# A change to a kernel

A Trainium2 kernel in raw Bass. Each change is traced through the code before it is run; then its result is given, and at the end why.

## The inputs

From the reference program:

~~~python
kernel_name = 'mk_adj_preln_d4_adj_r2_574c8e'
~~~

The reference program's inputs, by name, type and shape:

~~~text
x: float32 [4096, 128]
adj: float32 [4096, 4096]
L0_gnn_W: float32 [128, 128]
L0_gnn_a: float32 [64]
L1_gnn_W_self: float32 [128, 128]
L1_gnn_W_neigh: float32 [128, 128]
L2_gnn_W_msg: float32 [128, 128]
L2_gnn_b_msg: float32 [128]
L2_gnn_W_ih: float32 [384, 128]
L2_gnn_W_hh: float32 [384, 128]
L2_gnn_b_ih: float32 [384]
L2_gnn_b_hh: float32 [384]
L3_gnn_embed: float32 [128, 128]
L3_gnn_layer: float32 [256, 128]
L3_gnn_embed_bias: float32 [128]
L3_gnn_layer_bias: float32 [128]
~~~

## The kernel

This version passes the check below. Parts that the changes do not touch are left out, as marked.

~~~python
import concourse.bass as bass
from concourse import mybir
from contextlib import ExitStack
P = 128
N = 4096
D = 128
NT = N // P
TG = 4
NG = NT // TG
GW = TG * P
HEADS = 4
HD = D // HEADS
SPLIT = 1024.0
EPS_LN = 1e-5
EPS_BALL = 1e-7
MAX_TANH = 1.0 - 1e-6
SERIES_BELOW = 0.25
WIDE_SPREAD = 8.0
PIECE_T = NT // 2
PIECE = PIECE_T * P
NPIECE = 2 * NT
NBUF = 3
DVE_PART = PIECE // 2
ONE_FP8 = float(0x38)
PIECES_STATS, PIECES_PROJ, PIECES_SPLIT, PIECES_MAIN = 1, 1, 1, 5
PIECES_WEIGHTS = 2
FIRST_SPLIT = NG * (PIECES_STATS + PIECES_PROJ) + PIECES_WEIGHTS
FIRST_MAIN = FIRST_SPLIT + NG * PIECES_SPLIT
HI = D + HEADS + 1
LO = D + HEADS
OPW = HI + LO
CHUNKS = N // GW
TURNS_START, TURNS_ROWS, TURNS_MASK, TURNS_LOGITS, TURNS_OUT, TURNS_OPERAND = 3, 11, 3, 3, 4, 7
TURNS_HEAD = 4 + TURNS_LOGITS * CHUNKS + 5 + TURNS_OUT * CHUNKS + 1
TURNS_TILE = TURNS_MASK * CHUNKS + HEADS * TURNS_HEAD
TURN_ROWS = TURNS_START
TURN_ATTEND = TURN_ROWS + TURNS_ROWS * NT
TURN_OPERAND = TURN_ATTEND + TURNS_TILE * NT
TURN_END = TURN_OPERAND + TURNS_OPERAND * NT
MASKED = 1e9
M_SELF, M_NEIGH, M_MSG, M_HR, M_HZ, M_HN, M_EMB, M_TOP, M_BOT = range(9)
NM = 9
M_IH = NM
N_RAW = (NM + 3) * D
R_EMB, R_LAY = 0, D
R_COL = 2 * D
N_ROWS = R_COL + 8
W_TOP = 4096.0
def build_graph_stack(nc, x_rows, adj_pieces, proj, consts0, matrices, vectors, p1_rows, out_rows):
    fp32, fp16, u8, u32 = mybir.dt.float32, mybir.dt.float16, mybir.dt.uint8, mybir.dt.uint32
    fp8 = mybir.dt.float8e4
    ALU = mybir.AluOpType
    ACT = mybir.ActivationFunctionType
    AX = mybir.AxisListType
    import math
    SCALE = 1.0 / math.sqrt(HD)
    with ExitStack() as ctx:
        def sb(name, shape, dt):
            return ctx.enter_context(nc.sbuf_tensor(name, shape, dt))
        def sem(name):
            return ctx.enter_context(nc.semaphore(name))
        adj = sb("adj", [P, NT, NT, P], u8)
        x = sb("x", [P, NT, D], fp32)
        hs_a = sb("hs_a", [P, NT, 2, D], fp16)
        region_op = sb("region_op", [P, NT * OPW], fp16)
        region_st = sb("region_st", [P, NBUF * PIECE], fp32)
        ident = sb("ident", [P, D], fp32)
        ident16 = sb("ident16", [P, D], fp16)
        rowbuf = sb("rowbuf", [P, TG * HI], fp32)
# ... lines 70 to 83 left out
        E0 = 3 * D + 3 * HEADS
        xn_early = early[:, E0:E0 + 2 * GW].rearrange("p (b t d) -> p b t d", b=2, t=TG)
        hT_early = early[:, E0 + 2 * GW:E0 + 4 * GW].rearrange("p (b n) -> p b n", b=2)
        stage = region_st[:].rearrange("p (b n) -> p b n", b=NBUF)
        numden = rowbuf[:].rearrange("p (t c) -> p t c", c=HI)
        xn = rowbuf[:, 0:GW].rearrange("p (t d) -> p t d", d=D)
        at = [0]
        def take_words(n):
            at[0] += n
            return region_st[:, at[0] - n:at[0]]
# ... lines 94 to 98 left out
        def work():
            return take_words(GW)
        aT16, msgT, rT, zT, dT, row16, h3T16, z_rows = [work() for _ in range(8)]
        raw0 = ((NPIECE - 1) % NBUF + 1) * PIECE
        raw = region_st[:, raw0:raw0 + N_RAW].rearrange("p (m d) -> p m d", d=D)
        magnitude = region_st[:, raw0 + N_RAW:raw0 + N_RAW + NM * D].rearrange("p (m d) -> p m d", d=D)
        aT16 = aT16.bitcast(fp16).rearrange("p (a n) -> p a n", a=2)
# ... lines 106 to 115 left out
        def col4(i):
            return scr[:, 4 * i:4 * i + 4]
        def tiles(v):
            return v.rearrange("p (t d) -> p t d", d=D)
        def tile(v, t):
            return v[:, t * D:(t + 1) * D]
# ... lines 122 to 125 left out
        Z_ONLY, H_ONLY, BOTH = (0, 1), (1, 2), (0, 2)
        def pair(i, part):
            return scr[:, 4 * (i + part[0]):4 * (i + part[1])]
# ... lines 129 to 153 left out
        acc = ctx.enter_context(nc.psum_tensor("acc", [P, 8, GW], fp32))
        agg = acc[:, 0:2, :]
        bank = [acc[:, i, :] for i in range(8)]
        tr16 = bank[2].bitcast(fp16).rearrange("p (a n) -> p a n", a=2)
        S = {n: sem(n) for n in (
            "x_in", "proj_in", "c0_in", "c1_in", "c2_in", "landed", "conv_v", "conv_s",
            "consts_set", "dve_step", "act_step", "pool_step",
            "ve_ready", "rs_ready", "st_free", "wa_full", "wa_done", "xn0_ready", "tr0_full", "hT0_ready", "xp_full", "xp_read",
            "ext_ready", "extall_ready", "shift_ready", "w_ready", "whi_ready", "wlo_ready", "y_ready", "hi0_ready", "op0_ready",
# ... lines 163 to 167 left out
            "nrmh_ready", "nrme_ready", "nrmz_ready", "sqe_ready", "sqz_ready", "ln_in", "ln_out", "th_in", "th_out", "tha_in", "tha_out",
            "z_ready", "coef_ready", "zs_ready", "bhi_ready", "norms_full", "ssa_ready", "ssc_ready", "p2_full", "v_ready",
            "x4_ready", "out_done")}
        landing = [sem(f"landing{b}") for b in range(NBUF)]
        block = ctx.enter_context(nc.Block())
        def tile_of(g, t):
            return bass.ds(g * TG + t, 1)
        def group_of(g):
            return bass.ds(g * TG, TG)
        class Steps:
            def __init__(self, eng, s):
                self.eng, self.s, self.base, self.g, self.per, self.k = eng, s, 0, 0, 0, 0
            def loop(self, g, per):
                self.g, self.per, self.k = g, per, 0
            def end(self, trips):
                assert self.k == self.per, (self.k, self.per)
                self.base += trips * self.per
                self.g, self.per, self.k = 0, 0, 0
            def step(self, ins):
                ins.then_inc(self.s, 1)
                self.k += 1
                if not self.per:
                    self.base, self.k = self.base + 1, 0
            def settle(self):
                self.eng.wait_ge(self.s, self.base + self.g * self.per + self.k)
            def link(self, ins):
                self.step(ins)
                self.settle()
        @block.sync
        def _(sp):
            sp.dma_start(x[:], x_rows).then_inc(S["x_in"], 16)
            sp.dma_start(pw, proj).then_inc(S["proj_in"], 16)
            sp.dma_start(ident[:], consts0).then_inc(S["c0_in"], 16)
            for n in range(NBUF):
                sp.dma_start(stage[:, n, :], adj_pieces[n]).then_inc(landing[n], 16)
            sp.wait_ge(landing[0], 16)
            sp.sem_inc(S["landed"], 1)
            def relay_and_refill(r, n_of, b):
                nxt = (b + 1) % NBUF
                sp.wait_ge(landing[nxt], 16 * r + (32 if nxt == 0 else 16))
                sp.sem_inc(S["landed"], 1)
                sp.wait_ge(S["conv_v"], n_of + 1)
                sp.wait_ge(S["conv_s"], n_of + 1)
                sp.dma_start(stage[:, b, :], adj_pieces[bass.ds(n_of + NBUF, 1)].rearrange("a p n -> p (a n)")
                             if not isinstance(n_of, int) else adj_pieces[n_of + NBUF]).then_inc(landing[b], 16)
            rounds = (NPIECE - NBUF) // NBUF
            with sp.Fori(0, rounds) as r:
                for b in range(NBUF):
                    relay_and_refill(r, r * NBUF + b, b)
            for n in range(rounds * NBUF, NPIECE - NBUF):
                relay_and_refill(n // NBUF, n, n % NBUF)
            for n in range(NPIECE - NBUF + 1, NPIECE):
                sp.wait_ge(landing[n % NBUF], 16 * (n // NBUF + 1))
                sp.sem_inc(S["landed"], 1)
            sp.wait_ge(S["conv_v"], NPIECE - 1)
            sp.wait_ge(S["conv_s"], NPIECE - 1)
            sp.dma_start(raw.rearrange("p m d -> p (m d)"), matrices).then_inc(S["c1_in"], 16)
            sp.wait_ge(S["conv_v"], NPIECE)
            sp.wait_ge(S["conv_s"], NPIECE)
            sp.dma_start(vec, vectors).then_inc(S["c2_in"], 16)
            sp.wait_ge(S["flag_ready"], 1)
            general = sp.value_load(flag, min_val=0, max_val=1)
            with sp.If(general > 0):
                sp.wait_ge(S["c1_in"], 16)
                sp.wait_ge(S["c2_in"], 16)
                sp.dma_start(x[:], x_rows).then_inc(S["gen_in"], 16)
                sp.dma_start(gw, proj).then_inc(S["gen_in"], 16)
# ... lines 235 to 247 left out
            def fetch_p1(g):
                buf = p1_in[:, bass.ds(g % 2 * GW, GW)] if not isinstance(g, int) else p1_in[:, g % 2 * GW:(g % 2 + 1) * GW]
                sp.dma_start(tiles(buf), p1_rows[:, group_of(g), :]).then_inc(S["p1_in"], 16)
            def store(g):
                sp.wait_ge(S["x4_ready"], g + 1)
                sp.dma_start(out_rows[:, group_of(g), :], x[:, group_of(g), :]).then_inc(S["out_done"], 16)
# ... lines 254 to 264 left out
        def _(dve):
            v = nc.vector
            me = Steps(dve, S["dve_step"])
            def copy(dst, src):
                return v.tensor_scalar(dst, src, 1.0, None, ALU.mult)
            def convert(n):
                dve.wait_ge(S["landed"], n + 1)
                adj_flat = adj[:].rearrange("p i j n -> p (i j n)")
                src = region_st[:, bass.ds((n % NBUF) * PIECE, DVE_PART)]
                v.tensor_scalar(adj_flat[:, bass.ds(n * PIECE, DVE_PART)], src, ONE_FP8, None, ALU.mult).then_inc(S["conv_v"], 1)
            def anchor():
                v.memset(small[:, 50:51], 0.0)
            def statistics(g):
                anchor()
                for t in range(TG):
                    me.step(v.bn_stats(st[:, t, :], x[:, tile_of(g, t), :].rearrange("p a d -> p (a d)")))
                me.settle()
                anchor()
                for t in range(TG):
                    me.step(v.bn_aggr(mv[:, t, :], st[:, t, :]))
                me.settle()
                me.step(copy(mean[:, group_of(g)].rearrange("p (t a) -> p t a", a=1), mv[:, :, 0:1]))
                v.tensor_scalar(rs[:, group_of(g)].rearrange("p (t a) -> p t a", a=1), mv[:, :, 1:2], EPS_LN,
                                1.0 / SPLIT ** 2, ALU.add, ALU.mult).then_inc(S["ve_ready"], 1)
            def normalised(g, dst, steps=True):
                for t in range(TG):
                    last = v.tensor_scalar(dst(t), x[:, tile_of(g, t), :].rearrange("p a d -> p (a d)"),
                                           mean[:, tile_of(g, t)],
                                           rs[:, tile_of(g, t)], ALU.subtract, ALU.mult)
                    if steps and t < TG - 1:
                        me.step(last)
                return last
# ... lines 297 to 301 left out
            v.memset(small[:, 49:50], 0.0).then_inc(S["consts_set"], 1)
            dve.wait_ge(S["proj_in"], 16)
            me.step(copy(pwa[:, 0:D], pw[:, 0:D]))
            me.step(v.tensor_tensor_reduce(out=junk, in0=pw[:, D:2 * D], in1=pw[:, D:2 * D], scale=1.0, scalar=0.0,
                                           op0=ALU.mult, op1=ALU.add, accum_out=ext[:, 8:9]))
            dve.wait_ge(S["wa_full"], 1)
            copy(pwa[:, D:D + HEADS], bank[4][:, 0:HEADS]).then_inc(S["wa_done"], 1)
            dve.wait_ge(S["x_in"], 16)
            with dve.Fori(0, NG) as g:
                me.loop(g, 2 * TG + 1)
                statistics(g)
                convert(g)
            me.end(NG)
            dve.wait_ge(S["rs_ready"], NG)
            def early_rows(g):
                normalised(g, lambda t: xn_early[:, bass.ds(g % 2, 1), t, :].rearrange("p a d -> p (a d)")
                           if not isinstance(g, int) else xn_early[:, g % 2, t, :], steps=False).then_inc(S["xn0_ready"], 1)
            early_rows(0)
            with dve.Fori(1, NG) as g:
                convert(g + NG * PIECES_STATS - 1)
                dve.wait_ge(S["tr0_full"], g)
                early_rows(g)
            convert(NG * (PIECES_STATS + PIECES_PROJ) - 1)
            dve.wait_ge(S["xp_read"], NG)
            me.step(v.tensor_reduce(ext[:, 0:4], w[:].rearrange("p t h -> p h t"), AX.X, ALU.max))
            me.link(v.tensor_reduce(ext[:, 4:8], w[:].rearrange("p t h -> p h t"), AX.X, ALU.min))
            v.tensor_scalar(ext[:, 4:8], ext[:, 4:8], -1.0, None, ALU.mult).then_inc(S["ext_ready"], 1)
            convert(FIRST_SPLIT - 2)
            dve.wait_ge(S["extall_ready"], 1)
            me.link(v.tensor_tensor(rden[:, 0:4], extall[:, 0:4], extall[:, 4:8], ALU.add))
            me.link(v.tensor_reduce(wide, rden[:, 0:4], AX.X, ALU.max))
            me.link(v.tensor_scalar(wide, wide, WIDE_SPREAD / SCALE, None, ALU.is_gt))
            me.link(v.tensor_scalar(rden[:, 4:5], extall[:, 8:9], (60000.0 / SPLIT) ** 2 / D, None, ALU.is_gt))
            me.step(v.tensor_tensor(wide, wide, rden[:, 4:5], ALU.max))
            v.tensor_scalar(shift, extall[:, 0:4], -SCALE, math.log(SPLIT), ALU.mult, ALU.add).then_inc(S["shift_ready"], 1)
            convert(FIRST_SPLIT - 1)
            dve.wait_ge(S["w_ready"], HEADS)
            me.step(v.memset(op0[:, :, D + HEADS:HI], 1.0))
            dve.wait_ge(S["whi_ready"], 1)
            v.tensor_tensor(op0[:, :, HI + D:OPW], w[:], op0[:, :, D:D + HEADS], ALU.subtract).then_inc(S["wlo_ready"], 1)
            with dve.Fori(0, NG) as g:
                y = xp[:, group_of(g), :]
                yh = y.rearrange("p t (h d) -> p (t h) d", d=HD)
                wb = w[:, group_of(g), :].rearrange("p t h -> p (t h)")
                wb = wb.rearrange("p (c a) -> p c a", a=1).to_broadcast([P, TG * HEADS, HD])
                v.tensor_tensor(yh, yh, wb, ALU.mult).then_inc(S["y_ready"], 1)
                convert(g + FIRST_SPLIT)
                dve.wait_ge(S["y_ready"], g + 1)
                dve.wait_ge(S["hi0_ready"], g + 1)
                v.tensor_tensor(op0[:, group_of(g), HI:HI + D], y, op0[:, group_of(g), 0:D],
                                ALU.subtract).then_inc(S["op0_ready"], 1)
            def attend(g, n, prev):
                last = isinstance(g, int) and g == NG - 1
                for i in range(NPIECE - n if last else 3):
                    convert(n + i)
                    if i == 1 and prev is not None:
                        low_operand(prev, 0, xn, hs_a)
                if last:
                    dve.wait_ge(S["c1_in"], 16)
                    me.link(v.tensor_scalar(magnitude.bitcast(u32), raw[:, 0:NM, :].bitcast(u32), 0x7FFFFFFF, None, ALU.bitwise_and))
                    v.tensor_reduce(top, magnitude, AX.X, ALU.max).then_inc(S["top_ready"], 1)
                dve.wait_ge(S["acc_full"], (g + 1) * TG)
                sums = acc[:, bass.ds(g % 2 * TG, TG), :] if not isinstance(g, int) else acc[:, g % 2 * TG:(g % 2 + 1) * TG, :]
                me.step(v.tensor_scalar(deg[:, group_of(g)].rearrange("p (t a) -> p t a", a=1), sums[:, :, D + HEADS:HI],
                                        1.0, None, ALU.mult))
                me.link(v.tensor_scalar(rden.rearrange("p (t h) -> p t h", h=HEADS), sums[:, :, D:D + HEADS],
                                        1e-12, None, ALU.max))
                me.link(v.reciprocal(rden, rden))
                num = sums[:, :, 0:D].rearrange("p t (h d) -> p t h d", d=HD)
                rb = rden.rearrange("p (t h a) -> p t h a", h=HEADS, a=1).to_broadcast([P, TG, HEADS, HD])
                v.tensor_tensor(xn.rearrange("p t (h d) -> p t h d", d=HD), num, rb, ALU.mult).then_inc(S["acc_read"], 1)
                if not last:
                    convert(n + 3)
                dve.wait_ge(S["acc_read"], g + 1)
                me.link(v.tensor_tensor(x[:, group_of(g), :], x[:, group_of(g), :], xn, ALU.add))
                statistics(g)
                if not last:
                    convert(n + 4)
                high_operand(g, 0, xn)
                if last:
                    low_operand(g, 0, xn, hs_a)
            def high_operand(g, count, xnew):
                dve.wait_ge(S["rs_ready"], g + NG + count + 1)
                normalised(g, lambda t: xnew[:, t, :]).then_inc(S["xnew_ready"], 1)
            def low_operand(g, count, xnew, hs):
                dve.wait_ge(S["hi_ready"], g + count + 1)
                dve.wait_ge(S["xnew_ready"], g + count + 1)
                v.scalar_tensor_tensor(hs[:, group_of(g), 1, :], xnew, 0.0, hs[:, group_of(g), 0, :],
                                       ALU.max, ALU.subtract).then_inc(S["hs_ready"], 1)
                dve.wait_ge(S["hs_ready"], g + count + 1)
            attend(0, FIRST_MAIN, None)
            with dve.Fori(1, NG - 1) as g:
                me.loop(g - 1, 4 + 2 * TG + 1 + TG - 1)
                attend(g, g * PIECES_MAIN + FIRST_MAIN, g - 1)
            me.end(NG - 2)
            attend(NG - 1, (NG - 1) * PIECES_MAIN + FIRST_MAIN, NG - 2)
            def general_attention():
                turn = S["turn"]
                def row_of(v3, i):
                    return v3[:, bass.ds(i, 1), :].rearrange("p a d -> p (a d)")
                def tile_statistics(i, at, scale):
                    dve.wait_ge(turn, at)
                    anchor()
                    v.bn_stats(gst, row_of(x, i)).then_inc(turn, 1)
                    dve.wait_ge(turn, at + 1)
                    anchor()
                    v.bn_aggr(gmv, gst).then_inc(turn, 1)
                    dve.wait_ge(turn, at + 2)
                    v.tensor_scalar(grs, gmv[:, 1:2], EPS_LN, scale, ALU.add, ALU.mult).then_inc(turn, 1)
                    dve.wait_ge(turn, at + 4)
                    v.tensor_scalar(gxn, row_of(x, i), gmv[:, 0:1], grs, ALU.subtract, ALU.mult).then_inc(turn, 1)
# ... lines 413 to 513 left out
            def low_aggregate(g, count):
                dve.wait_ge(S["aThi_ready"], g + count + 1)
                src = agg[:, bass.ds((g + count) % 2, 1), :].rearrange("p a n -> p (a n)")
                v.scalar_tensor_tensor(aT16[:, 1, :], src, 1.0 / SPLIT, aT16[:, 0, :], ALU.mult,
                                       ALU.subtract).then_inc(S["aT_ready"], 1)
# ... lines 519 to 533 left out
            C = col4
            def artanh_start(part):
                nrm, (clipped, floored) = pair(NE_Z, part), (pair(CL, part), pair(NRM, part))
                me.step(v.tensor_scalar(floored, nrm, EPS_BALL, None, ALU.max))
                v.tensor_scalar(clipped, nrm, EPS_BALL, MAX_TANH, ALU.max, ALU.min).then_inc(S["ln_in"], 1)
            def artanh_series(part, count):
                clipped, square, series = pair(CL, part), pair(PP, part), pair(SER, part)
                dve.wait_ge(S["ln_in"], count)
                me.link(v.tensor_tensor(square, clipped, clipped, ALU.mult))
                me.step(v.reciprocal(pair(KAP, part), pair(NRM, part)))
                me.link(v.tensor_scalar(series, square, 1.0 / 11, None, ALU.mult))
                for k in (9, 7, 5, 3):
                    me.link(v.scalar_tensor_tensor(series, series, 1.0 / k, square, ALU.add, ALU.mult))
                me.step(v.scalar_tensor_tensor(series, series, 1.0, clipped, ALU.add, ALU.mult))
                me.step(v.tensor_scalar(pair(MASK, part), clipped, SERIES_BELOW, None, ALU.is_lt))
            def artanh_finish(part, count):
                series, at = pair(SER, part), pair(AT, part)
                dve.wait_ge(S["ln_out"], count)
                me.link(v.tensor_tensor(at, pair(LNP, part), pair(LNM, part), ALU.subtract))
                me.link(v.scalar_tensor_tensor(series, at, -0.5, series, ALU.mult, ALU.add))
                me.link(v.tensor_tensor(series, series, pair(MASK, part), ALU.mult))
                me.link(v.scalar_tensor_tensor(at, at, 0.5, series, ALU.mult, ALU.add))
                me.link(v.tensor_tensor(pair(KAP, part), at, pair(KAP, part), ALU.mult))
            def dots(e_tiles, bias, scale):
                for t in range(TG):
                    me.step(v.tensor_tensor_reduce(out=tile(dve_junk, t), in0=e_tiles(t), in1=bias, scale=scale,
                                                   scalar=0.0, op0=ALU.mult, op1=ALU.add, accum_out=C(DOT)[:, t:t + 1]))
            def exp_argument(kappa):
                me.link(v.tensor_tensor(C(N2), C(NE_E), kappa, ALU.mult))
                v.tensor_scalar(C(N2), C(N2), EPS_BALL, None, ALU.max).then_inc(S["th_in"], 1)
# ... lines 564 to 580 left out
            def ball_rows(e_tiles, bias):
                for t in range(TG):
                    me.step(v.tensor_scalar(tile(z_rows, t), e_tiles(t), C(CA)[:, t:t + 1], None, ALU.mult))
                me.settle()
                for t in range(TG):
                    last = v.scalar_tensor_tensor(tile(z_rows, t), bias, C(CB)[:, t:t + 1], tile(z_rows, t), ALU.mult, ALU.add)
                    if t < TG - 1:
                        me.step(last)
                last.then_inc(S["z_ready"], 1)
            def layer2(a, b, c):
                A, B, E = a is not None, b is not None, c is not None
# ... lines 592 to 656 left out
            def layer3(a, b):
                A, B = a is not None, b is not None
                def vrow(t):
                    return tile(dT, t)
# ... lines 661 to 712 left out
        def _(pool):
            q = nc.gpsimd
            def power(dst, src, half):
                return q.tensor_tensor(dst, src, half, ALU.pow)
            pool.wait_ge(S["consts_set"], 1)
            def inverse_deviation(g, count):
                pool.wait_ge(S["ve_ready"], g + count + 1)
                power(rs[:, group_of(g)], rs[:, group_of(g)], mhalf).then_inc(S["rs_ready"], 1)
            with pool.Fori(0, NG) as g:
                inverse_deviation(g, 0)
            pool.wait_ge(S["ext_ready"], 1)
            q.partition_all_reduce(extall, ext, P, bass.bass_isa.ReduceOp.max).then_inc(S["extall_ready"], 1)
            with pool.Fori(0, NG - 1) as g:
                inverse_deviation(g, NG)
            pool.wait_ge(S["top_ready"], 1)
            q.partition_all_reduce(topall, top, P, bass.bass_isa.ReduceOp.max).then_inc(S["topall_ready"], 1)
            inverse_deviation(NG - 1, NG)
            pool.wait_ge(S["flag_ready"], 1)
            general = pool.value_load(flag, min_val=0, max_val=1)
            with pool.If(general > 0):
                for first, per in ((TURN_ROWS, TURNS_ROWS), (TURN_OPERAND, TURNS_OPERAND)):
                    with pool.Fori(0, NT) as i:
                        pool.wait_ge(S["turn"], i * per + (first + 3))
                        power(grs, grs, mhalf[:, 0:1]).then_inc(S["turn"], 1)
                pool.wait_ge(S["turn"], TURN_END + 1)
            with pool.Fori(0, NG) as g:
                inverse_deviation(g, 2 * NG)
            def norm_h(g):
                pool.wait_ge(S["ssh_ready"], g + 1)
                power(col4(NE_H), col4(SSH), phalf).then_inc(S["nrmh_ready"], 1)
            def norm_e(g, count):
                pool.wait_ge(S["sqe_ready"], g + count + 1)
                power(col4(NE_E), col4(SSE), phalf).then_inc(S["nrme_ready"], 1)
            def norm_z(g):
                pool.wait_ge(S["sqz_ready"], g + 1)
                power(col4(NE_Z), col4(SSZ), phalf).then_inc(S["nrmz_ready"], 1)
            inverse_deviation(0, 3 * NG)
            with pool.Fori(1, NG) as g:
                norm_h(g - 1)
                norm_e(g - 1, 0)
                inverse_deviation(g, 3 * NG)
                norm_z(g - 1)
            norm_h(NG - 1)
            norm_e(NG - 1, 0)
            norm_z(NG - 1)
            def norms_3(g):
                pool.wait_ge(S["ssa_ready"], g + 1)
                power(col4(NE_H), col4(SSA), phalf).then_inc(S["nrmh_ready"], 1)
                pool.wait_ge(S["ssc_ready"], g + 1)
                power(col4(NE_Z), col4(SSC), phalf).then_inc(S["nrmz_ready"], 1)
            norms_3(0)
            with pool.Fori(1, NG) as g:
                norm_e(g - 1, NG)
                norms_3(g)
            norm_e(NG - 1, NG)
        @block.scalar
        def _(act):
            a = nc.scalar
            def convert(n):
                act.wait_ge(S["landed"], n + 1)
                adj_flat = adj[:].rearrange("p i j n -> p (i j n)")
                a.activation(adj_flat[:, bass.ds(n * PIECE + DVE_PART, PIECE - DVE_PART)],
                             region_st[:, bass.ds((n % NBUF) * PIECE + DVE_PART, PIECE - DVE_PART)], ACT.Copy,
                             scale=ONE_FP8).then_inc(S["conv_s"], 1)
            def relu_rows_T(g):
                act.wait_ge(S["tr0_full"], g + 1)
                dst = hT_early[:, bass.ds(g % 2, 1), :].rearrange("p a n -> p (a n)") if not isinstance(g, int) else hT_early[:, g % 2, :]
                a.activation(dst, bank[4], ACT.Relu, scale=1.0 / SPLIT).then_inc(S["hT0_ready"], 1)
            def projections(g):
                act.wait_ge(S["xp_full"], g + 1)
                for half in range(2):
                    b = bank[5 + half][:, 0:2 * (D + HEADS)].rearrange("p (t c) -> p t c", c=D + HEADS)
                    a.activation(xp[:, bass.ds(g * TG + 2 * half, 2), :], b[:, :, 0:D], ACT.Copy)
                    last = a.activation(w[:, bass.ds(g * TG + 2 * half, 2), :], b[:, :, D:D + HEADS], ACT.Copy)
                last.then_inc(S["xp_read"], 1)
            with act.Fori(0, NG) as g:
                convert(g)
            relu_rows_T(0)
            with act.Fori(1, NG) as g:
                convert(g + NG * PIECES_STATS - 1)
                relu_rows_T(g)
                projections(g - 1)
            projections(NG - 1)
            convert(NG * (PIECES_STATS + PIECES_PROJ) - 1)
            convert(FIRST_SPLIT - 2)
            act.wait_ge(S["shift_ready"], 1)
            for h in range(HEADS):
                wh = w[:, :, h:h + 1].rearrange("p t a -> p (t a)")
                a.activation(wh, wh, ACT.Exp, bias=shift[:, h:h + 1], scale=SCALE).then_inc(S["w_ready"], 1)
            act.wait_ge(S["w_ready"], HEADS)
            a.copy(op0[:, :, D:D + HEADS], w[:]).then_inc(S["whi_ready"], 1)
            convert(FIRST_SPLIT - 1)
            with act.Fori(0, NG) as g:
                act.wait_ge(S["y_ready"], g + 1)
                a.copy(op0[:, group_of(g), 0:D], xp[:, group_of(g), :]).then_inc(S["hi0_ready"], 1)
                convert(g + FIRST_SPLIT)
            def high_part(g, cnt, src, hs, func):
                act.wait_ge(S["xnew_ready"], g + cnt + 1)
                a.activation(hs[:, group_of(g), 0, :], src, func).then_inc(S["hi_ready"], 1)
            convert(FIRST_MAIN)
            with act.Fori(0, NG - 1) as g:
                for i in range(1, PIECES_MAIN):
                    convert(g * PIECES_MAIN + (FIRST_MAIN + i))
                convert(g * PIECES_MAIN + (FIRST_MAIN + PIECES_MAIN))
                high_part(g, 0, xn, hs_a, ACT.Relu)
            for n in range(FIRST_MAIN + (NG - 1) * PIECES_MAIN + 1, NPIECE):
                convert(n)
            high_part(NG - 1, 0, xn, hs_a, ACT.Relu)
            def own_rows_T(g, cnt):
                act.wait_ge(S["pre_tr"], g + cnt + 1)
                a.activation(hT16, tr16, ACT.Copy).then_inc(S["pre_hT"], 1)
            def high_aggregate(g, cnt, square):
                act.wait_ge(S["agg_full"], g + cnt + 1)
                src = agg[:, bass.ds((g + cnt) % 2, 1), :].rearrange("p a n -> p (a n)")
                if square:
                    a.activation(msgT, src, ACT.Square, scale=1.0 / SPLIT)
                a.activation(aT16[:, 0, :], src, ACT.Copy, scale=1.0 / SPLIT).then_inc(S["aThi_ready"], 1)
            def square_sums(src, sums, scale=1.0):
                for t in range(TG):
                    last = a.activation(tile(junk8, t), src(t), ACT.Square, scale=scale, accum_out=sums[:, t:t + 1])
                return last
            def logarithms(part, n):
                act.wait_ge(S["ln_in"], n)
                a.activation(pair(LNP, part), pair(CL, part), ACT.Ln, bias=1.0)
                a.activation(pair(LNM, part), pair(CL, part), ACT.Ln, bias=1.0, scale=-1.0).then_inc(S["ln_out"], 1)
            def tanh_of(n):
                act.wait_ge(S["th_in"], n)
                a.activation(col4(TH), col4(N2), ACT.Tanh).then_inc(S["th_out"], 1)
# ... lines 841 to 853 left out
            def layer2(s, b, c):
                A, B, E = s is not None, b is not None, c is not None
# ... lines 856 to 909 left out
            def layer3(c, b):
                A, B = c is not None, b is not None
# ... lines 912 to 928 left out
        def _(pe):
            mm = nc.tensor.matmul
            adj8 = adj[:].bitcast(fp8)
            def transposes(src, dst):
                for t in range(TG):
                    last = nc.tensor.transpose(dst[:, t * D:(t + 1) * D], src(t), ident[:])
                return last
            def per_tile(srcT, weights, dst):
                for t in range(TG):
                    last = mm(dst[:, t * D:(t + 1) * D], srcT[:, t * D:(t + 1) * D], weights, start=True, stop=True)
                return last
# ... lines 940 to 954 left out
            pe.wait_ge(S["wlo_ready"], 1)
            def attend(it, jts):
                for jt in jts:
                    mm(bank[it % (2 * TG)][:, 0:HI], adj8[:, it, jt, :], op0[:, jt, 0:HI], start=(jt == 0), stop=False)
                    last = mm(bank[it % (2 * TG)][:, 0:LO], adj8[:, it, jt, :], op0[:, jt, HI:OPW], start=False,
                              stop=(jt == NT - 1))
                return last
            def tile_is_in(it):
                pe.wait_ge(S["conv_v"], 2 * (it + 1))
                pe.wait_ge(S["conv_s"], 2 * (it + 1))
            for g in range(NG):
                pe.wait_ge(S["op0_ready"], g + 1)
                for it in range(2 * TG):
# ... lines 968 to 972 left out
            for it in range(2 * TG, NT):
                tile_is_in(it)
                if it % TG == 0:
                    pe.wait_ge(S["acc_read"], it // TG - 1)
                attend(it, range(NT)).then_inc(S["acc_full"], 1)
            def split_transposes(src):
                for part in range(2):
                    for t in range(TG):
                        last = nc.tensor.transpose(tr16[:, part, t * D:(t + 1) * D], src(part, t), ident16[:])
                return last
            def rows_times(srcT, m, dst):
                for t in range(TG):
                    for part, other in ((0, 0), (0, 1), (1, 0)):
                        last = mm(tile(dst, t), srcT[:, part, t * D:(t + 1) * D], w16[:, other, m, :],
                                  start=(part + other == 0), stop=(part == 1))
                return last
            def matrix_times(m, srcT, dst, stop=True):
                for other, part in ((0, 0), (0, 1), (1, 0)):
                    last = mm(dst, w16[:, other, m, :], srcT[:, part, :], start=(part + other == 0), stop=(stop and other == 1))
                return last
            def own_transposes(s):
                c = s % NG
                if s == 0:
                    pe.wait_ge(S["w16_ready"], 1)
                hs = hs_a if s < NG else hs_b
                split_transposes(lambda part, t: hs[:, c * TG + t, part, :]).then_inc(S["pre_tr"], 1)
            def own_self(s):
                pe.wait_ge(S["pre_hT"], s + 1)
                if s:
                    pe.wait_ge(S["xnew_ready"], s + NG)
                else:
                    pe.wait_ge(S["w16_ready"], 1)
                rows_times(hT16, M_SELF, bank[4]).then_inc(S["l1_self"], 1)
            def neighbours(s):
                pe.wait_ge(S["aT_ready"], s + 1)
                rows_times(aT16, M_NEIGH, bank[3]).then_inc(S["l1_neigh"], 1)
            def hidden_gates(s):
                pe.wait_ge(S["pre_hT"], s + 1)
                if s > NG:
                    pe.wait_ge(S["rz_ready"], s - NG)
                    pe.wait_ge(S["x3_ready"], s - NG)
                    if s > NG + 1:
                        pe.wait_ge(S["p1_ready"], s - NG - 1)
                else:
                    pe.wait_ge(S["hs_ready"], 2 * NG)
                matrix_times(M_HR, hT16, bank[4], stop=False)
                matrix_times(M_HZ, hT16, bank[5], stop=False)
                matrix_times(M_HN, hT16, bank[7])
            def message(s):
                pe.wait_ge(S["aT_ready"], s + 1)
                if s > NG:
                    pe.wait_ge(S["t_ready"], s - NG)
                matrix_times(M_MSG, aT16, bank[6]).then_inc(S["msg_full"], 1)
            def message_gates(s):
                pe.wait_ge(S["msg_ready"], s - NG + 1)
                mm(bank[4], tile(w_ih, 0), msgT, start=False, stop=True)
                mm(bank[5], tile(w_ih, 1), msgT, start=False, stop=True)
                mm(bank[6], tile(w_ih, 2), msgT, start=True, stop=True).then_inc(S["gates_full"], 1)
            def update_back(s):
                pe.wait_ge(S["u_ready"], s - NG + 1)
                for t in range(TG):
                    last = nc.tensor.transpose(tile(bank[7], t), tile(zT, t), ident[:])
                last.then_inc(S["uT_full"], 1)
            def new_transposes(s):
                pe.wait_ge(S["row16_ready"], s - NG + 1)
                split_transposes(lambda part, t: row16[:, part, t, :]).then_inc(S["h3_tr"], 1)
            def embed(s):
                pe.wait_ge(S["h3T_ready"], s - NG + 1)
                if s > NG:
                    pe.wait_ge(S["z_ready"], s - NG)
                rows_times(h3T16, M_EMB, bank[3]).then_inc(S["emb_full"], 1)
            def own_part(s):
                if s > NG:
                    pe.wait_ge(S["p1_ready"], s - NG)
                if s + 1 < 2 * NG:
                    pe.wait_ge(S["rz_ready"], s - NG + 2)
                rows_times(h3T16, M_TOP, bank[4]).then_inc(S["top_full"], 1)
            def norms(s):
                pe.wait_ge(S["aT_ready"], s + 1)
                for t in range(TG):
                    last = mm(bank[5][:, t:t + 1], tile(msgT, t), ones_col, start=True, stop=True)
                last.then_inc(S["norms_full"], 1)
            def bottom(s):
                pe.wait_ge(S["aT_ready"], s + 1)
                if s == 2 * NG:
                    pe.wait_ge(S["z_ready"], NG)
                rows_times(aT16, M_BOT, bank[3]).then_inc(S["p2_full"], 1)
# ... lines 1060 to 1065 left out
            FIRST, SECOND, THIRD = 2 * NG, 2 * NG + 1, 2 * NG + 2
# ... lines 1067 to 1069 left out
            def aggregate(s, first, end):
                layer, c = s // NG + 1, s % NG
                hs = hs_b if layer == 2 else hs_a
                if s >= 2 and first == 0:
                    pe.wait_ge(S["aT_ready"], s - 1)
                dst = agg[:, s % 2, :].rearrange("p (a b) -> p a b", a=TG)
                for k in range(first, end):
                    jt, part = k // 2, k % 2
                    if s == THIRD and k in after_first:
                        after_first[k](FIRST)
                    if s == THIRD and k in after_second:
                        after_second[k](SECOND)
                    if s == 1 and k in both_zero:
                        both_zero[k](0)
                    if k and s not in (0, 1, SECOND, THIRD) and k in after[(s - 1) // NG + 1]:
                        after[(s - 1) // NG + 1][k](s - 1)
                    if k in late and NG <= s - 2 < 2 * NG - 1:
                        late[k](s - 2)
                    if k in back and NG <= s - 1 < 2 * NG - 1:
                        back[k](s - 1)
                    if s and k in own[layer]:
                        own[layer][k](s)
                    if (c == 0 or s == SECOND) and jt % TG == 0 and part == 0:
                        pe.wait_ge(S["hs_ready"], (layer - 1) * NG + jt // TG + 1)
                    last = mm(dst, hs[:, jt, part, :], adj8[:, c * TG:(c + 1) * TG, jt, :],
                              start=(k == 0), stop=(k == 2 * NT - 1))
                if end == 2 * NT:
                    last.then_inc(S["agg_full"], 1)
            aggregate(0, 0, 36)
            pe.wait_ge(S["acc_read"], NG)
            pe.wait_ge(S["odd_ready"], 1)
            mm(bank[4][0:1, 0:1], odd, ones_col, start=True, stop=True).then_inc(S["odd_sum"], 1)
# ... lines 1102 to 1158 left out
def kernel(**inputs):
# ... lines 1160 to 1184 left out
    args = [nc.dram_tensor(k, a.shape, _mybir.dt.from_np(a.dtype), kind="ExternalInput").ap() for k, a in arrays.items()]
    p1 = nc.dram_tensor("p1_rows", (P, NT, D), _mybir.dt.float32, kind="Internal").ap()
    out = nc.dram_tensor("out_rows", (P, NT, D), _mybir.dt.float32, kind="ExternalOutput").ap()
# ... lines 1188 to 1191 left out
~~~

## The check

Each version is built for the chip and then run in the instruction-level simulator with its race detector on. The run must end, and the outputs must be finite and agree with the reference within bounds. A version can fail by a data race, a semaphore race, a deadlock, NaN or inf, wrong values, a read of memory that it has not written, or a refusal by the build. The simulator fills memory that was never written with NaN and refuses most reads of bytes that still belong to an earlier tile. The race detector takes semaphore waits and drains, with what follows from them, as order. Queue order serves between TensorE's matmuls and transposes, except in the row-tile case below; on another engine it does not order a compute instruction's write after an earlier compute instruction's read, whatever the distance. It also counts as data races, when nothing orders them, two engines on one PSUM bank and 32-partition quadrant, reads included; two matmuls from different row tiles of one tiling mode into one bank and quadrant; and two Pool instructions in which different Q7 cores both read or both write the same 16 partitions, the cores being counted from each operand's start partition. A wait on an engine's compute instruction covers its earlier compute instructions. Most reads of SBUF or PSUM bytes last written under another tensor's name are refused, padding included.

## Change 1, to the kernel above

~~~diff
--- before.py
+++ after.py
@@ -19,13 +19,9 @@
 PIECE_T = NT // 2
 PIECE = PIECE_T * P
 NPIECE = 2 * NT
-NBUF = 3
-DVE_PART = PIECE // 2
 ONE_FP8 = float(0x38)
-PIECES_STATS, PIECES_PROJ, PIECES_SPLIT, PIECES_MAIN = 1, 1, 1, 5
-PIECES_WEIGHTS = 2
-FIRST_SPLIT = NG * (PIECES_STATS + PIECES_PROJ) + PIECES_WEIGHTS
-FIRST_MAIN = FIRST_SPLIT + NG * PIECES_SPLIT
+WORK = 3 * PIECE
+AHEAD = 8
 HI = D + HEADS + 1
 LO = D + HEADS
 OPW = HI + LO
@@ -63,7 +59,7 @@
         x = sb("x", [P, NT, D], fp32)
         hs_a = sb("hs_a", [P, NT, 2, D], fp16)
         region_op = sb("region_op", [P, NT * OPW], fp16)
-        region_st = sb("region_st", [P, NBUF * PIECE], fp32)
+        region_st = sb("region_st", [P, WORK], fp32)
         ident = sb("ident", [P, D], fp32)
         ident16 = sb("ident16", [P, D], fp16)
         rowbuf = sb("rowbuf", [P, TG * HI], fp32)
@@ -84,7 +80,6 @@
         E0 = 3 * D + 3 * HEADS
         xn_early = early[:, E0:E0 + 2 * GW].rearrange("p (b t d) -> p b t d", b=2, t=TG)
         hT_early = early[:, E0 + 2 * GW:E0 + 4 * GW].rearrange("p (b n) -> p b n", b=2)
-        stage = region_st[:].rearrange("p (b n) -> p b n", b=NBUF)
         numden = rowbuf[:].rearrange("p (t c) -> p t c", c=HI)
         xn = rowbuf[:, 0:GW].rearrange("p (t d) -> p t d", d=D)
         at = [0]
@@ -99,7 +94,7 @@
         def work():
             return take_words(GW)
         aT16, msgT, rT, zT, dT, row16, h3T16, z_rows = [work() for _ in range(8)]
-        raw0 = ((NPIECE - 1) % NBUF + 1) * PIECE
+        raw0 = PIECE
         raw = region_st[:, raw0:raw0 + N_RAW].rearrange("p (m d) -> p m d", d=D)
         magnitude = region_st[:, raw0 + N_RAW:raw0 + N_RAW + NM * D].rearrange("p (m d) -> p m d", d=D)
         aT16 = aT16.bitcast(fp16).rearrange("p (a n) -> p a n", a=2)
@@ -156,7 +151,7 @@
         bank = [acc[:, i, :] for i in range(8)]
         tr16 = bank[2].bitcast(fp16).rearrange("p (a n) -> p a n", a=2)
         S = {n: sem(n) for n in (
-            "x_in", "proj_in", "c0_in", "c1_in", "c2_in", "landed", "conv_v", "conv_s",
+            "x_in", "proj_in", "c0_in", "c1_in", "c2_in",
             "consts_set", "dve_step", "act_step", "pool_step",
             "ve_ready", "rs_ready", "st_free", "wa_full", "wa_done", "xn0_ready", "tr0_full", "hT0_ready", "xp_full", "xp_read",
             "ext_ready", "extall_ready", "shift_ready", "w_ready", "whi_ready", "wlo_ready", "y_ready", "hi0_ready", "op0_ready",
@@ -168,7 +163,7 @@
             "nrmh_ready", "nrme_ready", "nrmz_ready", "sqe_ready", "sqz_ready", "ln_in", "ln_out", "th_in", "th_out", "tha_in", "tha_out",
             "z_ready", "coef_ready", "zs_ready", "bhi_ready", "norms_full", "ssa_ready", "ssc_ready", "p2_full", "v_ready",
             "x4_ready", "out_done")}
-        landing = [sem(f"landing{b}") for b in range(NBUF)]
+        adj_in = [sem(f"adj_in{it}") for it in range(NT)]
         block = ctx.enter_context(nc.Block())
         def tile_of(g, t):
             return bass.ds(g * TG + t, 1)
@@ -198,32 +193,7 @@
             sp.dma_start(x[:], x_rows).then_inc(S["x_in"], 16)
             sp.dma_start(pw, proj).then_inc(S["proj_in"], 16)
             sp.dma_start(ident[:], consts0).then_inc(S["c0_in"], 16)
-            for n in range(NBUF):
-                sp.dma_start(stage[:, n, :], adj_pieces[n]).then_inc(landing[n], 16)
-            sp.wait_ge(landing[0], 16)
-            sp.sem_inc(S["landed"], 1)
-            def relay_and_refill(r, n_of, b):
-                nxt = (b + 1) % NBUF
-                sp.wait_ge(landing[nxt], 16 * r + (32 if nxt == 0 else 16))
-                sp.sem_inc(S["landed"], 1)
-                sp.wait_ge(S["conv_v"], n_of + 1)
-                sp.wait_ge(S["conv_s"], n_of + 1)
-                sp.dma_start(stage[:, b, :], adj_pieces[bass.ds(n_of + NBUF, 1)].rearrange("a p n -> p (a n)")
-                             if not isinstance(n_of, int) else adj_pieces[n_of + NBUF]).then_inc(landing[b], 16)
-            rounds = (NPIECE - NBUF) // NBUF
-            with sp.Fori(0, rounds) as r:
-                for b in range(NBUF):
-                    relay_and_refill(r, r * NBUF + b, b)
-            for n in range(rounds * NBUF, NPIECE - NBUF):
-                relay_and_refill(n // NBUF, n, n % NBUF)
-            for n in range(NPIECE - NBUF + 1, NPIECE):
-                sp.wait_ge(landing[n % NBUF], 16 * (n // NBUF + 1))
-                sp.sem_inc(S["landed"], 1)
-            sp.wait_ge(S["conv_v"], NPIECE - 1)
-            sp.wait_ge(S["conv_s"], NPIECE - 1)
             sp.dma_start(raw.rearrange("p m d -> p (m d)"), matrices).then_inc(S["c1_in"], 16)
-            sp.wait_ge(S["conv_v"], NPIECE)
-            sp.wait_ge(S["conv_s"], NPIECE)
             sp.dma_start(vec, vectors).then_inc(S["c2_in"], 16)
             sp.wait_ge(S["flag_ready"], 1)
             general = sp.value_load(flag, min_val=0, max_val=1)
@@ -267,11 +237,6 @@
             me = Steps(dve, S["dve_step"])
             def copy(dst, src):
                 return v.tensor_scalar(dst, src, 1.0, None, ALU.mult)
-            def convert(n):
-                dve.wait_ge(S["landed"], n + 1)
-                adj_flat = adj[:].rearrange("p i j n -> p (i j n)")
-                src = region_st[:, bass.ds((n % NBUF) * PIECE, DVE_PART)]
-                v.tensor_scalar(adj_flat[:, bass.ds(n * PIECE, DVE_PART)], src, ONE_FP8, None, ALU.mult).then_inc(S["conv_v"], 1)
             def anchor():
                 v.memset(small[:, 50:51], 0.0)
             def statistics(g):
@@ -310,7 +275,6 @@
             with dve.Fori(0, NG) as g:
                 me.loop(g, 2 * TG + 1)
                 statistics(g)
-                convert(g)
             me.end(NG)
             dve.wait_ge(S["rs_ready"], NG)
             def early_rows(g):
@@ -318,15 +282,12 @@
                            if not isinstance(g, int) else xn_early[:, g % 2, t, :], steps=False).then_inc(S["xn0_ready"], 1)
             early_rows(0)
             with dve.Fori(1, NG) as g:
-                convert(g + NG * PIECES_STATS - 1)
                 dve.wait_ge(S["tr0_full"], g)
                 early_rows(g)
-            convert(NG * (PIECES_STATS + PIECES_PROJ) - 1)
             dve.wait_ge(S["xp_read"], NG)
             me.step(v.tensor_reduce(ext[:, 0:4], w[:].rearrange("p t h -> p h t"), AX.X, ALU.max))
             me.link(v.tensor_reduce(ext[:, 4:8], w[:].rearrange("p t h -> p h t"), AX.X, ALU.min))
             v.tensor_scalar(ext[:, 4:8], ext[:, 4:8], -1.0, None, ALU.mult).then_inc(S["ext_ready"], 1)
-            convert(FIRST_SPLIT - 2)
             dve.wait_ge(S["extall_ready"], 1)
             me.link(v.tensor_tensor(rden[:, 0:4], extall[:, 0:4], extall[:, 4:8], ALU.add))
             me.link(v.tensor_reduce(wide, rden[:, 0:4], AX.X, ALU.max))
@@ -334,7 +295,6 @@
             me.link(v.tensor_scalar(rden[:, 4:5], extall[:, 8:9], (60000.0 / SPLIT) ** 2 / D, None, ALU.is_gt))
             me.step(v.tensor_tensor(wide, wide, rden[:, 4:5], ALU.max))
             v.tensor_scalar(shift, extall[:, 0:4], -SCALE, math.log(SPLIT), ALU.mult, ALU.add).then_inc(S["shift_ready"], 1)
-            convert(FIRST_SPLIT - 1)
             dve.wait_ge(S["w_ready"], HEADS)
             me.step(v.memset(op0[:, :, D + HEADS:HI], 1.0))
             dve.wait_ge(S["whi_ready"], 1)
@@ -345,17 +305,14 @@
                 wb = w[:, group_of(g), :].rearrange("p t h -> p (t h)")
                 wb = wb.rearrange("p (c a) -> p c a", a=1).to_broadcast([P, TG * HEADS, HD])
                 v.tensor_tensor(yh, yh, wb, ALU.mult).then_inc(S["y_ready"], 1)
-                convert(g + FIRST_SPLIT)
                 dve.wait_ge(S["y_ready"], g + 1)
                 dve.wait_ge(S["hi0_ready"], g + 1)
                 v.tensor_tensor(op0[:, group_of(g), HI:HI + D], y, op0[:, group_of(g), 0:D],
                                 ALU.subtract).then_inc(S["op0_ready"], 1)
-            def attend(g, n, prev):
+            def attend(g, prev):
                 last = isinstance(g, int) and g == NG - 1
-                for i in range(NPIECE - n if last else 3):
-                    convert(n + i)
-                    if i == 1 and prev is not None:
-                        low_operand(prev, 0, xn, hs_a)
+                if prev is not None:
+                    low_operand(prev, 0, xn, hs_a)
                 if last:
                     dve.wait_ge(S["c1_in"], 16)
                     me.link(v.tensor_scalar(magnitude.bitcast(u32), raw[:, 0:NM, :].bitcast(u32), 0x7FFFFFFF, None, ALU.bitwise_and))
@@ -370,13 +327,9 @@
                 num = sums[:, :, 0:D].rearrange("p t (h d) -> p t h d", d=HD)
                 rb = rden.rearrange("p (t h a) -> p t h a", h=HEADS, a=1).to_broadcast([P, TG, HEADS, HD])
                 v.tensor_tensor(xn.rearrange("p t (h d) -> p t h d", d=HD), num, rb, ALU.mult).then_inc(S["acc_read"], 1)
-                if not last:
-                    convert(n + 3)
                 dve.wait_ge(S["acc_read"], g + 1)
                 me.link(v.tensor_tensor(x[:, group_of(g), :], x[:, group_of(g), :], xn, ALU.add))
                 statistics(g)
-                if not last:
-                    convert(n + 4)
                 high_operand(g, 0, xn)
                 if last:
                     low_operand(g, 0, xn, hs_a)
@@ -389,12 +342,12 @@
                 v.scalar_tensor_tensor(hs[:, group_of(g), 1, :], xnew, 0.0, hs[:, group_of(g), 0, :],
                                        ALU.max, ALU.subtract).then_inc(S["hs_ready"], 1)
                 dve.wait_ge(S["hs_ready"], g + count + 1)
-            attend(0, FIRST_MAIN, None)
+            attend(0, None)
             with dve.Fori(1, NG - 1) as g:
                 me.loop(g - 1, 4 + 2 * TG + 1 + TG - 1)
-                attend(g, g * PIECES_MAIN + FIRST_MAIN, g - 1)
+                attend(g, g - 1)
             me.end(NG - 2)
-            attend(NG - 1, (NG - 1) * PIECES_MAIN + FIRST_MAIN, NG - 2)
+            attend(NG - 1, NG - 2)
             def general_attention():
                 turn = S["turn"]
                 def row_of(v3, i):
@@ -714,6 +667,12 @@
             q = nc.gpsimd
             def power(dst, src, half):
                 return q.tensor_tensor(dst, src, half, ALU.pow)
+            def fetch(it):
+                src = adj_pieces[2 * it:2 * it + 2].rearrange("a p n -> p a n")
+                dst = adj[:].bitcast(fp8)[:, it, :, :].rearrange("p (a j) n -> p a (j n)", a=2)
+                pool.dma_start(dst, src).then_inc(adj_in[it], 16)
+            for it in range(AHEAD):
+                fetch(it)
             pool.wait_ge(S["consts_set"], 1)
             def inverse_deviation(g, count):
                 pool.wait_ge(S["ve_ready"], g + count + 1)
@@ -722,7 +681,9 @@
                 inverse_deviation(g, 0)
             pool.wait_ge(S["ext_ready"], 1)
             q.partition_all_reduce(extall, ext, P, bass.bass_isa.ReduceOp.max).then_inc(S["extall_ready"], 1)
-            with pool.Fori(0, NG - 1) as g:
+            for g in range(NG - 1):
+                for it in range(AHEAD + g * TG, min(AHEAD + (g + 1) * TG, NT)):
+                    fetch(it)
                 inverse_deviation(g, NG)
             pool.wait_ge(S["top_ready"], 1)
             q.partition_all_reduce(topall, top, P, bass.bass_isa.ReduceOp.max).then_inc(S["topall_ready"], 1)
@@ -768,12 +729,6 @@
         @block.scalar
         def _(act):
             a = nc.scalar
-            def convert(n):
-                act.wait_ge(S["landed"], n + 1)
-                adj_flat = adj[:].rearrange("p i j n -> p (i j n)")
-                a.activation(adj_flat[:, bass.ds(n * PIECE + DVE_PART, PIECE - DVE_PART)],
-                             region_st[:, bass.ds((n % NBUF) * PIECE + DVE_PART, PIECE - DVE_PART)], ACT.Copy,
-                             scale=ONE_FP8).then_inc(S["conv_s"], 1)
             def relu_rows_T(g):
                 act.wait_ge(S["tr0_full"], g + 1)
                 dst = hT_early[:, bass.ds(g % 2, 1), :].rearrange("p a n -> p (a n)") if not isinstance(g, int) else hT_early[:, g % 2, :]
@@ -785,39 +740,25 @@
                     a.activation(xp[:, bass.ds(g * TG + 2 * half, 2), :], b[:, :, 0:D], ACT.Copy)
                     last = a.activation(w[:, bass.ds(g * TG + 2 * half, 2), :], b[:, :, D:D + HEADS], ACT.Copy)
                 last.then_inc(S["xp_read"], 1)
-            with act.Fori(0, NG) as g:
-                convert(g)
             relu_rows_T(0)
             with act.Fori(1, NG) as g:
-                convert(g + NG * PIECES_STATS - 1)
                 relu_rows_T(g)
                 projections(g - 1)
             projections(NG - 1)
-            convert(NG * (PIECES_STATS + PIECES_PROJ) - 1)
-            convert(FIRST_SPLIT - 2)
             act.wait_ge(S["shift_ready"], 1)
             for h in range(HEADS):
                 wh = w[:, :, h:h + 1].rearrange("p t a -> p (t a)")
                 a.activation(wh, wh, ACT.Exp, bias=shift[:, h:h + 1], scale=SCALE).then_inc(S["w_ready"], 1)
             act.wait_ge(S["w_ready"], HEADS)
             a.copy(op0[:, :, D:D + HEADS], w[:]).then_inc(S["whi_ready"], 1)
-            convert(FIRST_SPLIT - 1)
             with act.Fori(0, NG) as g:
                 act.wait_ge(S["y_ready"], g + 1)
                 a.copy(op0[:, group_of(g), 0:D], xp[:, group_of(g), :]).then_inc(S["hi0_ready"], 1)
-                convert(g + FIRST_SPLIT)
             def high_part(g, cnt, src, hs, func):
                 act.wait_ge(S["xnew_ready"], g + cnt + 1)
                 a.activation(hs[:, group_of(g), 0, :], src, func).then_inc(S["hi_ready"], 1)
-            convert(FIRST_MAIN)
-            with act.Fori(0, NG - 1) as g:
-                for i in range(1, PIECES_MAIN):
-                    convert(g * PIECES_MAIN + (FIRST_MAIN + i))
-                convert(g * PIECES_MAIN + (FIRST_MAIN + PIECES_MAIN))
+            with act.Fori(0, NG) as g:
                 high_part(g, 0, xn, hs_a, ACT.Relu)
-            for n in range(FIRST_MAIN + (NG - 1) * PIECES_MAIN + 1, NPIECE):
-                convert(n)
-            high_part(NG - 1, 0, xn, hs_a, ACT.Relu)
             def own_rows_T(g, cnt):
                 act.wait_ge(S["pre_tr"], g + cnt + 1)
                 a.activation(hT16, tr16, ACT.Copy).then_inc(S["pre_hT"], 1)
@@ -960,8 +901,7 @@
                               stop=(jt == NT - 1))
                 return last
             def tile_is_in(it):
-                pe.wait_ge(S["conv_v"], 2 * (it + 1))
-                pe.wait_ge(S["conv_s"], 2 * (it + 1))
+                pe.wait_ge(adj_in[it], 16)
             for g in range(NG):
                 pe.wait_ge(S["op0_ready"], g + 1)
                 for it in range(2 * TG):
@@ -1095,6 +1035,7 @@
                               start=(k == 0), stop=(k == 2 * NT - 1))
                 if end == 2 * NT:
                     last.then_inc(S["agg_full"], 1)
+            pe.wait_ge(S["acc_read"], NG - 1)
             aggregate(0, 0, 36)
             pe.wait_ge(S["acc_read"], NG)
             pe.wait_ge(S["odd_ready"], 1)
~~~

### Trace

**Step 1. Diff, in order.**
- Constants: `NBUF`, `DVE_PART` and the `PIECES_*` names go. `WORK = 3 * PIECE` = 6144 words and `AHEAD = 8` arrive.
- `region_st` becomes `[P, WORK]`; `stage` goes; `raw0 = PIECE`.
- `landed`, `conv_v`, `conv_s` and three `landing` semaphores go; 32 `adj_in` arrive.
- SP: staging and its waits go. `c1_in` and `c2_in` loads issue at once.
- DVE and ACT: every `convert` goes; `attend(g, prev)` has a new signature; ACT's high parts become one loop.
- Pool: `fetch(it)` writes `adj` by casting DMA, 8 at the start and the others in a Python loop.
- PE: `tile_is_in` waits `adj_in[it]`; a wait on `acc_read >= NG - 1` precedes `aggregate(0, 0, 36)`.

**Step 2. Sizes.** PIECE = 16·128 = 2048, and NBUF·PIECE was 6144, so `region_st` keeps its size. Old `raw0` was (63 % 3 + 1)·2048 = 2048, the same value. `raw` covers 2048..3584 and `magnitude` 3584..4736, below 6144. About 26 more semaphores are added. The printed names plus five left-out lines of the same density come to some 120, so the total stays under the 256 on the core, of which some are reserved.

**Step 3. Is the new DMA legal and of the right shape?** Source `adj_pieces[2*it:2*it+2]` is [2,128,2048] fp32, viewed [128,2,2048]. Destination `adj[:, it]` is [128,32,128] fp8, viewed [128,2,2048]. Piece 2·it formerly went to flat offset 2·it·2048 = it·4096, which is the start of tile `it`, so the bytes match. The Trainium skill's DMA page allows a cast only from GpSimd, and `pool.dma_start` is that engine. An entry 1.0 casts to fp8 0x38, which `ONE_FP8` gave before; zero stays zero. Partition is dim 0 on the SBUF side. The run is contiguous, so descriptors are few.

**Step 4. Are all tiles fetched, and in time?** Start: 0..7. Loop g=0: 8..11; g=3: 20..23; g=5: 28..31; g=6: `range(32, 32)`, none. Each tile has its own semaphore, raised once by 16, so no wait can be met by another DMA. Could Pool block before a needed fetch? PE tiles 0..7 serve acc groups 0 and 1. The fetch of 8..11 waits only for `ext_ready`, reached from projections and not from attention. Tiles 12..15 wait for `ve_ready >= 9`, from `attend(0)`, whose tiles are in. Tiles 28..31 wait for group 4's statistics, whose tiles 16..19 came at g=2. No cycle closes.

**Step 5. Could early aliases live in `adj`?** `early` is declared in left-out lines. Tiles 0..7 are pieces 0..15, and the passing code also converted those during statistics and projections (8 + 8 pieces). Yet those writes came spaced out, so early timing is different for the first tiles. With no printed alias in tiles 0..7, nothing shows a conflict. Tiles from 8 follow `ext_ready`, which DVE raises after `xp_read >= NG`, past the last use of `xn_early` and `hT_early`.

**Step 6. Early `c1_in` and `c2_in` loads.** Does anything use `region_st` first? The former staging DMAs filled all three buffers from the start, so no printed early data lives there. `magnitude` waits `c1_in >= 16`. Its writes start past `raw`. The work tiles share words with `raw`, but belong to layer code after the weights; those consumers are partly left out. The destinations `raw` and `vec` were already both loaded before layer 1.

**Step 7. DVE without `convert`.** In the statistics loop, is `mv` overwritten while `tensor_scalar` still reads it? The next trip steps four `bn_stats` and settles before `bn_aggr`; a wait on a later instruction covers the earlier reader. `st` is settled before reuse. The step count 2·4+1 = 9 never included `convert`. The early loop: g=1 uses slot 1; g=2 rewrites slot 0 after `tr0_full >= 2`; g=7 rewrites slot 1 after `tr0_full >= 7`.

**Step 8. DVE attention.** `low_operand(prev)` now comes first. At g=1 it waits `hi_ready >= 1` and `xnew_ready >= 1`, then `hs_ready >= 1`. ACT's `high_part(0)` needs only `xnew_ready >= 1`, so it runs. Only afterwards does `xn` get rewritten, so both readers are done. At g=7, `low_operand(6)` precedes everything, and the closing one needs `hi_ready >= 8`, which the ACT trip g=7 gives. `rden` at g=0: its old reader precedes `shift_ready`, ACT waits for that before `w_ready`, and DVE waits `w_ready >= 4`. In a later trip `acc_read` covers it. Per trip the steps are 4 + 9 + 3 = 16, as `me.loop` says.

**Step 9. ACT without `convert`.** The `landed` waits also ordered ACT after older DVE work. Is that needed? `relu_rows_T(2)` rewrites slot 0 after `projections(0)`, which waited `xp_full >= 1`, so PE had read it. `op0` copies follow `w_ready` and `shift_ready`; later ones follow `y_ready`. Writes to `hs_a` follow `xnew_ready`, past DVE's use of `xp`.

**Step 10. PE banks after the removed conversion waits.** Tile 8 waits `acc_read >= 1` for banks 0..3; tile 12 waits 2 for banks 4..7; tile 28 waits 6. `aggregate(0, 0, 36)` writes bank 0, last used by group 6 (tile 24). Its reader is the seventh `acc_read`. Formerly DVE's last conversions implied that; now `pe.wait_ge(S["acc_read"], NG - 1)` is 7 and supplies it exactly. Group 7 sits in banks 4..7 and may still be read, and the aggregate does not touch them. Its `hs_ready` waits reach 5 at jt=16, available before group 7 ends.

**Step 11. Other readers of `adj`.** PE has waited for all `adj_in` before the aggregates, by the printed loop from 8 on and by left-out lines 968 to 972 for 0..7, whose `tile_is_in` is kept. The general path's DVE reads follow `acc_full` of 32, which follows PE's waits on every DMA.

**Step 12. Pool loop.** `inverse_deviation(g, NG)` with integers gives `ve_ready` thresholds 9..15, then 16 after `top_ready`. `top_ready` is raised in `attend(7)` before `acc_full`, so Pool is not held. `bass.ds(g * TG, TG)` takes integers, as in the call with `NG - 1`.

**Step 13. Weighing.** No fault follows from the printed lines. The riskiest access is PE's write to bank 0 after the last attention tiles, which the added `acc_read` wait closes. Next are the casting writes into `adj`, closed by one semaphore per tile. What remains is residual risk in left-out consumers and aliases. The forecast is a pass.

Verdict before the run: it passes the check (chance of passing: 83 in 100).

### Result

The version passed the check. It also gave the right result on a Trainium2 chip.

## Why change 1 passed

A near version failed with a data race:

~~~text
PsumBankConflict: PSUM bank conflict (core 0): PE WRITE(acc) and the earlier DVE READ(acc) both use PSUM bank 0, partitions 0-31, and nothing orders them: the earlier instruction is DVE instruction #300 and engine PE is only synchronized with DVE instructions through #278.
Prior Instruction I-487 : DVE TensorTensor out=[dt.float32@rowbuf_set:[[532, 128], [1, 512]]] in=[dt.float32@acc_set:R[DVE_tmp_490][[4096, 128], [512, 4], [1, 128]], dt.float32@small_set+32:[[252, 128], [1, 16], [0, 32]]] op=AluOpType.mult  update:S[acc_read]++1
[cut]
~~~

From that version to this one:

~~~diff
--- before.py
+++ after.py
@@ -1036,4 +1036,5 @@
                 if end == 2 * NT:
                     last.then_inc(S["agg_full"], 1)
+            pe.wait_ge(S["acc_read"], NG - 1)
             aggregate(0, 0, 36)
             pe.wait_ge(S["acc_read"], NG)
~~~

The weak place is PSUM bank 0 when attention hands over to aggregation. Tiles 24 to 27 (group 6) accumulate in banks 0 to 3. DVE then reads them in the multiply that raises `acc_read` to 7. `aggregate(0, 0, 36)` writes `agg[:, 0]`, which is bank 0. PE's last earlier `acc_read` wait, at tile 28, asks for 28 // 4 - 1 = 6. The `hs_ready` waits inside the aggregate start at 1 and reach 5, so none of them implies group 6's read.

In the kernel before the change, `tile_is_in(31)` waited for `conv_v` of 64. DVE issues pieces 61 to 63 in `attend(7)`, after that seventh multiply. Waiting for `adj_in[31]` orders PE only behind DVE's statistics of group 4, for which Pool waited (`ve_ready >= 13`) before it issued that fetch; it says nothing about group 6's read. The new `pe.wait_ge(S["acc_read"], NG - 1)` asks for 7 and restores the order.

The near version lacks only that line. Its message names a PE write and a DVE multiply reading `acc` in bank 0, with the update `update:S[acc_read]++1`. The register-held start fits a loop trip, and #300 is 22 instructions after #278, the length of one trip from the multiply of g = 5, which PE's wait for 6 covers, to that of g = 6. The rule, from the message and the Trainium skill's PSUM page, is that two engines on one bank and quadrant need ordering. This write could also overwrite sums not yet read. The near version on the chip: not run.

The trace in hindsight. Step 10 decided it: it found bank 0, the old order through DVE's last conversions, the need for 7 and the line that supplies it. Recounting gives 6 at tile 28, 7 for the new wait and `hs_ready` up to 5, as written.

Step 2's semaphore total is an estimate over left-out lines. Steps 5, 6 and 9 lean on unprinted aliases and PE lines, and step 11 on lines 968 to 972 and the general path. The run, on simulator and chip, shows no fault on the path these inputs take; whether they reach the general path is not printed.

To carry over. When conversion waits are replaced by DMA waits, list what else the old semaphore ordered: here a DVE read of a PSUM bank that PE reuses, for which PE needs its own `acc_read` wait.
